# A change to a kernel

A Trainium2 kernel in raw Bass. Each change is traced through the code before it is run; then its result is given, and at the end why.

## The inputs

From the reference program:

~~~python
kernel_name = 'mk_gnn_resnorm_d1_gnn_r8_697fc6'
~~~

The reference program's inputs, by name, type and shape:

~~~text
x: float32 [6250, 256]
src: int32 [100000]
dst: int32 [100000]
L0_gnn_Wq: float32 [256, 256]
L0_gnn_bq: float32 [256]
L0_gnn_Wk: float32 [256, 256]
L0_gnn_bk: float32 [256]
L0_gnn_Wv: float32 [256, 256]
L0_gnn_bv: float32 [256]
L0_gnn_Wp: float32 [256, 256]
L0_gnn_bp: float32 [256]
L0_gnn_ln_g: float32 [256]
L0_gnn_ln_b: float32 [256]
L0_gnn_W1: float32 [1024, 256]
L0_gnn_b1: float32 [1024]
L0_gnn_W2: float32 [256, 1024]
L0_gnn_b2: float32 [256]
~~~

## The kernel

This version passes the check below. Parts that the changes do not touch are left out, as marked.

~~~python
import concourse.bass as bass
from concourse import mybir
from contextlib import ExitStack
P = 128
C, H = 256, 8
HD = C // H
HIDDEN = 4 * C
KC = C // P
FC = HIDDEN // P
ACC = C + H
TILES = 4
SLOTS = 8
HALF_TURN = SLOTS // 2
HALF = 16
WIN = 32
WINDOW_STARTS = (0, 10, 25, 41)
PAIR_TILES = 2 * TILES
# ... lines 18 to 25 left out
SB = 2 * P
X_SLOTS = 5
ST_SLOTS = 4
EARLY_Q = 2
CHECK_FROM = 3
# ... lines 31 to 44 stand in the diff
    PAIRS = BATCHES // 2
# ... lines 46 to 53 stand in the diff
    Q_UNITS = EARLY_Q + TURNS - 1
    Q_CHECKED = (PAIRS - 2) // 4
    ROWS = UNITS * SB
    KV_HALVES = sum(kv_halves(u) for u in range(UNITS))
    SUPERBLOCKS = -(-nodes // SB)
    FIRST_ROWS = nodes - (SUPERBLOCKS - 1) * SB
    WINDOWS = -(-nodes // P)
    CHECKED = PAIRS // 4
# ... lines 62 to 83 stand in the diff
                bases, out):
    f32, f32r, i32 = mybir.dt.float32, mybir.dt.float32r, mybir.dt.int32
    ALU, ACT, AX = mybir.AluOpType, mybir.ActivationFunctionType, mybir.AxisListType
    kv_dram = nc.dram_tensor("kv_rows", [KV_HALVES * P, 2 * C], f32).ap()
    q_dram = nc.dram_tensor("q_rows", [Q_UNITS * SB, C], f32).ap()
    agg_dram = nc.dram_tensor("agg_rows", [ROWS, ACC], f32).ap()
    ctx, early = ExitStack(), ExitStack()
    with ctx:
        def sb(name, shape, dt=f32, stack=ctx):
            return stack.enter_context(nc.sbuf_tensor(name, shape, dt))
        def sem(name):
            return ctx.enter_context(nc.semaphore(name))
        iota_row = sb("iota_row", [P, P])
        iota_col = sb("iota_col", [P, 1])
        ident = sb("ident", [P, P])
# ... lines 99 to 105 left out
        wqkv_in = sb("wqkv_in", [P, KC, 3 * C])
# ... lines 107 to 110 left out
        w2_sb = sb("w2_sb", [P, FC * C])
        bias_rows = sb("bias_rows", [2, 7 * C], f32r)
        lngb_sb = sb("lngb_sb", [P, KC, 2])
        b1_sb = sb("b1_sb", [P, FC])
        general_flag = sb("general_flag", [1, 1], i32)
        bases_sb = sb("bases_sb", [P, PAIRS + 1], i32)
        dloc = sb("dloc", [P, EDGE_COLS])
        base_rise = sb("base_rise", [P, PAIRS])
        carry_all = sb("carry_all", [P, PAIRS])
# ... lines 120 to 127 stand in the diff
        onehotT = sb("onehotT", [P, 4, 2 * P])
        onehot = sb("onehot", [P, 4, PAIR_TILES, WIN])
        qwin = sb("qwin", [P, 4, C])
        ev = sb("ev", [P, 2, PAIR_TILES, ACC])
        acc_sb = sb("acc_sb", [P, 2, ACC])
        agg_in = sb("agg_in", [P, 2, ACC])
# ... lines 134 to 141 left out
        hT = sb("hT", [P, KC, SB])
        hid = sb("hid", [P, FC, SB])
# ... lines 144 to 146 left out
        mv = sb("mv", [P, 4, 2])
        root = sb("root", [P, 4, 6])
# ... lines 149 to 162 stand in the diff
        xT_parts = sb("xT_parts", [P, 2, 2, KC, SB], f32r, early)
        kv_out = sb("kv_out", [P, ST_SLOTS, 2, 2 * C], f32, early)
        q_out = sb("q_out", [P, EARLY_Q, 2, C], f32, early)
        bq_sb = sb("bq_sb", [P, C], f32, early)
        early.close()
        kv = sb("kv", [P, SLOTS, TILES, 2 * C])
        prod = sb("prod", [P, PAIR_TILES * C])
        staged = sb("staged", [P, 2, ACC])
# ... lines 171 to 173 left out
        bank4 = ctx.enter_context(nc.psum_tensor("bank4", [P, 512], f32))
        bank5 = ctx.enter_context(nc.psum_tensor("bank5", [P, 512], f32))
        bank6 = ctx.enter_context(nc.psum_tensor("bank6", [P, 512], f32))
        bank7 = ctx.enter_context(nc.psum_tensor("bank7", [P, 512], f32))
# ... lines 178 to 189 left out
        s_bias = sem("bias_parts")
        s_lo = sem("bias_lo_row_in")
# ... lines 192 to 195 left out
        s_mm = sem("kv_projected")
# ... lines 197 to 199 left out
        s_kvst = [sem(f"kv_stored{t}") for t in range(ST_SLOTS)]
        s_qst = sem("q_stored")
        s_chk = sem("check_steps")
# ... lines 203 to 210 left out
        s_start = sem("window_starts_ready")
        s_dist = sem("distances_ready")
# ... lines 213 to 218 stand in the diff
        s_xgT = sem("x_rows_transposed")
        s_xgTc = sem("x_columns_copied")
        s_xkvm = sem("x_rows_projected")
        s_oh = sem("onehots_ready")
        s_ohT = sem("transposed_onehots_ready")
# ... lines 224 to 229 left out
        s_ev = sem("weighted_ready")
# ... lines 231 to 254 left out
        f_ev = sem("ffn1_biased")
# ... lines 256 to 269 left out
        g_ohT = sem("general_onehot_transposed")
# ... lines 271 to 291 left out
        def exists(n, count):
            return 0 <= n < count if isinstance(n, int) else True
        def turns(eng, body):
            for turn in range(LOOP_FROM):
                body(turn, turn // 2, turn % 2)
            if LOOPED:
                with eng.Fori(LOOP_FROM // 2, LOOP_FROM // 2 + LOOPED) as r:
                    body(2 * r, r, 0)
                    body(2 * r + 1, r, 1)
            for turn in range(LOOP_FROM + 2 * LOOPED, TURNS):
                body(turn, turn // 2, turn % 2)
        def gathered(n):
# ... lines 304 to 309 stand in the diff
            return min(4 * s + 3, PAIRS) if isinstance(s, int) else 4 * s + 3
        def general_tiles(eng, window_start=None, group_start=None, tile=None, window_end=None):
# ... lines 312 to 330 left out
        def gather_rows(rows, index):
            return nc.gpsimd.indirect_dma_start(
                out=rows, out_offset=None, in_=kv_dram,
                in_offset=bass.IndirectOffsetOnAxis(ap=index, axis=0))
# ... lines 335 to 342 left out
        def wv_transposes(bank=bank6):
# ... lines 344 to 348 left out
        def copy_wvT(bank=bank6):
            return nc.scalar.activation(wvT[:], bank[:], ACT.Copy)
        def bias_matmul(rows, col):
            cols = slice(col, col + rows.shape[1])
            nc.tensor.matmul(rows, one_rows[:], bias_rows[:, cols], start=True, stop=False)
# ... lines 354 to 361 left out
        def first_residual(x_rows=x_in):
            return nc.vector.tensor_tensor(x2[:], bank6[:].rearrange("p (a c) -> p a c", c=C), x_rows[:], ALU.add)
        def second_residual(x_rows=x_in):
# ... lines 365 to 376 left out
        def ffn1_pair(pair, bank=bank7):
# ... lines 378 to 384 left out
        def bias_pair(pair, bank=bank7):
# ... lines 386 to 392 left out
        def ffn2_part(fs, bank=bank6):
# ... lines 394 to 401 left out
        def output_sum(bank=bank6):
            return nc.vector.tensor_tensor(z[:], bank[:].rearrange("p (a c) -> p a c", c=C), xx[:], ALU.add)
        def moments(tiles, step):
            rows = [(i, x2[:, i] if i < 2 else z[:, i - 2]) for i in range(tiles.start, tiles.stop)]
# ... lines 406 to 423 left out
        def scale_rows(to, rows, first, tiles=range(2)):
# ... lines 425 to 437 left out
        def load_sums(s):
            stored, rows = node_rows(s, agg_dram, agg_in)
            return nc.sync.dma_start(rows, stored)
        def load_x(s, x_rows=x_in):
            stored, rows = node_rows(s, x, x_rows)
            return nc.sync.dma_start(rows, stored)
        def store_out(s):
            stored, rows = node_rows(s, out, y_out)
# ... lines 446 to 448 left out
        def _(sp):
# ... lines 450 to 465 left out
            sp.dma_start(bkv_sb[:], b_kv.broadcast_to([P, 2 * C])).then_inc(s_bq, 16)
            sp.dma_start(bq_sb[:], b_q.broadcast_to([P, C])).then_inc(s_bq, 16)
# ... lines 468 to 470 left out
            sp.dma_start(bases_sb[:], bases.broadcast_to([P, PAIRS + 1])).then_inc(s_dst, 16)
            sp.dma_start(x_src_sb[:], x_src).then_inc(s_xsrc, 16)
# ... lines 473 to 476 left out
            for u in range(UNITS):
                halves = kv_halves(u)
                sp.wait_ge(s_kvb, 2 * u + halves)
                sp.dma_start(kv_dram[u * SB:u * SB + halves * P, :].rearrange("(a p) n -> p a n", p=P),
                             kv_out[:, u % ST_SLOTS, 0:halves]).then_inc(s_kvst[u % ST_SLOTS], 16)
                if u < EARLY_Q:
                    sp.wait_ge(s_qb, u + 1)
                    sp.dma_start(q_dram[u * SB:(u + 1) * SB, :].rearrange("(a p) n -> p a n", p=P), q_out[:, u])\
                        .then_inc(s_qst, 16)
# ... lines 486 to 505 left out
            def load_next_rows(turn, t):
                sp.wait_ge(s_ohT, 4 * turn + 2 * t + 2)
# ... lines 508 to 560 left out
            def load_last_x(s):
                sp.wait_ge(f_x, 16 * s)
                sp.wait_ge(f_qst, 16 * (Q_UNITS - EARLY_Q))
# ... lines 564 to 572 left out
            def edges(turn, r, parity):
                for i in range(SLOTS):
# ... lines 575 to 578 left out
                    elif i == 0 and isinstance(turn, int) and turn > 0:
                        sp.wait_ge(f_qst, 16 * (Q_UNITS - EARLY_Q))
# ... lines 581 to 616 left out
            def general():
                sp.sem_inc(g_turn, 1)
                def window(w):
                    sp.wait_ge(g_turn, w * (HALVES * HALF) + 1)
                    sp.sem_inc(s_gate_sp, 1)
                    sp.dma_start(qwin[:, 0], q_dram[bass.ds(w * P, P), :]).then_inc(g_q, 16)
                def group(n, g):
                    sp.wait_ge(g_turn, n * HALF + 1)
                    sp.sem_inc(s_gate_sp, 1)
                    sp.dma_start(src_sb[:, 0], edge_src[:, bass.ds(g * HALF, HALF)]).then_inc(g_src, 16)
                    sp.dma_start(g_dst_sb[:], edge_dst[:, bass.ds(g * HALF, HALF)]).then_inc(g_dst, 16)
                def store(w):
                    sp.wait_ge(g_turn, (w + 1) * (HALVES * HALF) + 1)
                    sp.sem_inc(s_gate_sp, 1)
                    sp.dma_start(agg_dram[bass.ds(w * P, P), :], acc_sb[:, 0]).then_inc(g_st, 16)
# ... lines 632 to 647 left out
        def _(pool):
            nc.gpsimd.memset(ident[:], 0.0).then_inc(s_ident, 1)
# ... lines 650 to 661 left out
            for i in range(TILES):
# ... lines 663 to 668 left out
            pool.wait_ge(s_placer, TILES)
            nc.gpsimd.affine_select(out=ident[:], in_=ident[:], compare_op=ALU.not_equal, fill=1.0,
# ... lines 671 to 683 stand in the diff
            def edges(turn, r, parity):
                for i in range(SLOTS):
                    n = SLOTS * turn + i
# ... lines 687 to 689 left out
                    if i % 4 == 0:
                        pool.wait_ge(s_src[buffer], 16 * (r + 1))
# ... lines 692 to 698 stand in the diff
            def general():
                def group(n, g):
                    pool.wait_ge(g_src, 16 * (n + 1))
                def tile(m, n, i):
                    pool.wait_ge(g_turn, m + 1)
                    pool.sem_inc(s_gate_pool, 1)
                    gather_rows(kv[:, 0, 0, :], src_sb[:, 0, i:i + 1]).then_inc(g_kv[i], 16)
# ... lines 706 to 708 left out
        def _(pe):
# ... lines 710 to 728 left out
            for u in range(UNITS):
                if u:
                    pe.wait_ge(s_xlo, u + 1)
                for a in range(kv_halves(u)):
# ... lines 733 to 735 left out
                    if n == 0:
                        first_rows(quad[:, 0, :]).then_inc(s_mm, 1)
# ... lines 738 to 741 left out
                    ) for k in range(KC)]).then_inc(s_mm, 1)
# ... lines 743 to 749 left out
                for a in range(2):
                    rows = (bank4, bank5)[u % 2][:, a * C:(a + 1) * C]
# ... lines 752 to 761 left out
            def q_rows(p, slot, uses):
                pe.wait_ge(s_qwin[slot], 64 * uses)
                pe.wait_ge(s_ohT, p + 1)
                if exists(p - 1, PAIRS):
                    pe.wait_ge(s_prod, p)
                for odd in range(2):
                    for i in range(TILES):
                        rows = slice(WIN * i, WIN * (i + 1))
                        last = nc.tensor.matmul(quad[:, i, odd * C:(odd + 1) * C],
                                                onehotT[rows, slot, odd * P:(odd + 1) * P], qwin[rows, slot],
                                                start=True, stop=True)
                last.then_inc(s_qe, 1)
            def sums(p, slot):
                if exists(p - 1, PAIRS):
                    pe.wait_ge(s_accc, p)
                for odd in range(2):
                    if odd == 0 or is_last(p):
                        pe.wait_ge(s_ev, p + 1 + odd)
# ... lines 780 to 786 left out
            def project_q(turn):
# ... lines 788 to 790 left out
                for a in range(2):
                    bias_matmul(bank6[:, a * C:(a + 1) * C], 6 * C)
                    for k in range(KC):
# ... lines 794 to 813 stand in the diff
                    pe.wait_ge(f_qb, s + 2)
                if exists(s - 2, SUPERBLOCKS):
                    pe.wait_ge(f_z, s - 1)
                wv_transposes().then_inc(f_wvT, 1)
            def project_out(s):
                pe.wait_ge(f_wvTc, s + 1)
                if isinstance(s, int) and s == 0:
                    pe.wait_ge(s_wp, 16)
                out_projection().then_inc(f_y, 1)
            def transpose_h(s):
                pe.wait_ge(f_hn, s + 1)
                if exists(s - 1, SUPERBLOCKS):
                    pe.wait_ge(f_ev, 4 * s)
                h_transposes().then_inc(f_hTp, 1)
            def ffn1(s, pair, bank=bank7):
# ... lines 829 to 831 left out
                if pair > 0 and bank is bank7:
                    pe.wait_ge(f_ev, 4 * s + pair)
                ffn1_pair(pair, bank).then_inc(f_f1, 1)
# ... lines 835 to 846 left out
            def edges(turn, r, parity):
# ... lines 848 to 850 left out
                for j in range(HALF_TURN):
                    p = 4 * turn + j
                    q_rows(p + 1, (j + 1) % 4, turn + (j + 1) // 4 + 1)
                    if exists(p - 1, PAIRS):
                        sums(p - 1, (j + 3) % 4)
                    node_steps(turn, 2 * j)
                    if exists(p - 1, PAIRS):
# ... lines 858 to 868 stand in the diff
                    transpose_wv(turn - 1)
                if i == 3 and exists(turn - 1, SUPERBLOCKS):
# ... lines 871 to 877 left out
            def last_edges(turn):
# ... lines 879 to 886 left out
                pe.wait_ge(f_ev, 4 * a + 1)
# ... lines 888 to 892 left out
                pe.wait_ge(f_ev, 4 * a + 2)
# ... lines 894 to 901 left out
                ffn2_part(range(FC // 2, FC)).then_inc(f_f2, 1)
                transpose_h(b)
            def last_ffn1(s, pair, bank):
                pe.wait_ge(f_hT, s + 1)
                ffn1_pair(pair, quad[:, bank]).then_inc(f_f1, 1)
            pe.wait_ge(s_const, 9)
            pe.wait_ge(s_place, 2)
            pe.wait_ge(s_kvb, KV_HALVES)
            pe.wait_ge(s_qb, EARLY_Q)
# ... lines 911 to 919 stand in the diff
            pe.wait_ge(s_prod, PAIRS + 1)
            last_ffn1(s - 1, 0, 2)
            pe.wait_ge(f_wv, s + 1)
            pe.wait_ge(s_accc, PAIRS)
            wv_transposes(bank4).then_inc(f_wvT, 1)
# ... lines 925 to 929 left out
            pe.wait_ge(f_tail, FC // 2)
# ... lines 931 to 933 left out
            pe.wait_ge(f_tail, FC)
            ffn2_part(range(FC // 2, FC), bank4).then_inc(f_f2, 1)
            for pair in range(4):
                last_ffn1(s, pair, (2, 3, 0, 1)[pair])
            pe.wait_ge(s_ev, PAIRS + 1)
            pe.wait_ge(f_x2, s + 1)
            for a, bank in enumerate((bank5, bank6)):
                rows = bank[:, 0:C]
                bias_matmul(rows, 2 * C)
                for f in range(FC):
                    if a == 0:
                        pe.wait_ge(f_tail, FC + f + 1)
                    done = nc.tensor.matmul(rows, hid[:, f, a * P:(a + 1) * P], w2_sb[:, f * C:(f + 1) * C],
                                            start=False, stop=(f == FC - 1))
                done.then_inc(f_f2, 1)
# ... lines 949 to 960 stand in the diff
                    pe.sem_inc(s_gate_pe, 1)
                general_tiles(pe, window_start=window, tile=tile)
                def nodes(s):
# ... lines 964 to 974 left out
                    pe.wait_ge(g_node, done + 3 + FC)
                    ffn2_part(range(FC)).then_inc(g_node, 1)
# ... lines 977 to 979 left out
        def _(act):
            def x_high(u):
                act.wait_ge(s_x[u % X_SLOTS], 16 * (u // X_SLOTS + 1))
                if u >= 2:
                    act.wait_ge(s_mm, 2 * u - 2)
                    act.wait_ge(s_qm, min(u - 1, EARLY_Q))
                nc.scalar.activation(xT_parts[:, u % 2, 0], xT_sb[:, u % X_SLOTS], ACT.Copy).then_inc(s_xhi, 1)
            def weight_high(t):
                ks, cols = weight_part(t)
                act.wait_ge(s_w[t], 16)
                nc.scalar.activation(wqkv_sb[:, 0, ks, cols], wqkv_in[:, ks, cols], ACT.Copy).then_inc(s_whi, 1)
# ... lines 991 to 994 left out
            for u in range(1, UNITS):
                x_high(u)
                if u == min(BIAS_SPLIT[0], UNITS - 1):
                    act.wait_ge(s_rows, 16 * 3)
                    nc.scalar.activation(bias_rows[0:1], bias_in[:], ACT.Copy).then_inc(s_bias, 1)
            def transposed_onehots(p, slot, uses):
                act.wait_ge(s_drow[slot // 2], 16 * uses)
                if exists(p - 1, PAIRS):
                    act.wait_ge(s_ohT, p)
                nc.scalar.activation(distance[:], dst_rows[:, slot // 2, slot % 2 * 2 * P:(slot % 2 + 1) * 2 * P],
                                     ACT.Abs, bias=minus_start[:, bass.ds(p, 1)]).then_inc(s_dist, 1)
# ... lines 1006 to 1008 left out
                nc.scalar.activation(onehotT[:, slot], distance[:], ACT.Relu, scale=-1.0, bias=one_col[:])                    .then_inc(s_ohT, 1)
            def exponent(p, slot, tiles=slice(0, PAIR_TILES)):
                half = tiles.start // TILES
                act.wait_ge(s_clip, p + 1 + half)
                if exists(p - 1, PAIRS):
                    act.wait_ge(s_ev, p + half)
# ... lines 1015 to 1021 left out
            def stage(p, slot):
# ... lines 1023 to 1025 left out
                nc.scalar.activation(staged[:, slot % 2], bank4[:, 0:ACC], ACT.Copy).then_inc(s_stc, 1)
            def copy_sums(p, slot):
# ... lines 1028 to 1030 left out
                nc.scalar.activation(acc_sb[:, slot % 2], bank4[:, 0:ACC], ACT.Copy).then_inc(s_accc, 1)
            def select_carry(p, slot):
                nc.scalar.activation(place[:, slot % 2, 0:1], carry_all[:, bass.ds(p, 1)], ACT.Copy).then_inc(s_csel, 1)
            def copy_q(turn):
                act.wait_ge(f_qm, turn + 1)
# ... lines 1036 to 1059 stand in the diff
                    act.wait_ge(f_hTp, c)
                scale_rows(hn, x2, 0).then_inc(f_hn, 1)
# ... lines 1062 to 1076 left out
            def ffn1_bias(s, pair, bank=bank7):
# ... lines 1078 to 1080 left out
                bias_pair(pair, bank).then_inc(f_ev, 1)
            def gelu(s):
                act.wait_ge(f_ev, 4 * s + 4)
                gelu_hidden().then_inc(f_gelu, 1)
            def last_gelus(s, fs):
                act.wait_ge(f_f2, s)
                for f in fs:
                    act.wait_ge(f_f1, 4 * s + f // 2 + 1)
# ... lines 1089 to 1108 stand in the diff
                    scale_h(turn - 1)
            def late_steps(turn, i):
                if i == 4 and exists(turn - 2, SUPERBLOCKS):
# ... lines 1112 to 1114 left out
            def edges(turn, r, parity):
                if isinstance(turn, int) and turn == TURNS - 1:
# ... lines 1117 to 1134 left out
            def last_edges(turn):
# ... lines 1136 to 1152 left out
                act.wait_ge(f_ev, 4 * a + 4)
                gelu_hidden(range(FC // 2)).then_inc(f_half, 1)
# ... lines 1155 to 1157 left out
                gelu_hidden(range(FC // 2, FC)).then_inc(f_gelu, 1)
# ... lines 1159 to 1162 left out
            act.wait_ge(s_kvb, KV_HALVES)
            act.wait_ge(s_qb, EARLY_Q)
            act.wait_ge(s_const, 9)
            nc.scalar.activation(bank5[:, IOTA_COL:IOTA_COL + WIN], iota_row[:, 0:WIN], ACT.Copy).then_inc(s_iota, 1)
            act.wait_ge(s_start, 1)
            act.wait_ge(s_rise, 2)
# ... lines 1169 to 1175 stand in the diff
            act.wait_ge(f_wvT, s + 1)
            act.wait_ge(f_y, s)
            copy_wvT(bank4).then_inc(f_wvTc, 1)
            last_gelus(s - 1, range(2, FC))
# ... lines 1180 to 1182 left out
            last_gelus(s, range(FC))
# ... lines 1184 to 1188 left out
            def general():
                def tile(m, n, i):
                    act.wait_ge(g_ohT, m + 1)
                    nc.scalar.activation(onehotT[:, 0, 0:P], bank4[:, 0:P], ACT.Copy).then_inc(g_ohTc, 1)
# ... lines 1193 to 1196 left out
                def nodes(s):
# ... lines 1198 to 1206 left out
                    act.wait_ge(g_node, done + 2 + FC)
# ... lines 1208 to 1211 left out
        def _(dve):
# ... lines 1213 to 1216 left out
            def add_biases(u):
                for a in range(kv_halves(u)):
                    n = 2 * u + a
                    dve.wait_ge(s_mm, n + 1)
                    if a == 0 and u >= ST_SLOTS:
                        dve.wait_ge(s_kvst[u % ST_SLOTS], 16 * (u // ST_SLOTS))
# ... lines 1223 to 1227 left out
                nc.vector.tensor_tensor(q_out[:, u],
                                        (bank4, bank5)[u % 2][:].rearrange("p (a c) -> p a c", c=C),
                                        bq_sb[:].unsqueeze(1).broadcast_to([P, 2, C]), ALU.add).then_inc(s_qb, 1)
# ... lines 1231 to 1254 left out
            def check_step(k):
# ... lines 1256 to 1260 left out
                if k == 1:
                    dve.wait_ge(s_dloc, 1)
                    dve.wait_ge(s_placer, TILES)
                    for i in range(TILES):
                        nc.vector.memset(tile_start[:, :, i], float(WINDOW_STARTS[i])).then_inc(s_tstart, 1)
                    dve.wait_ge(s_tstart, TILES)
                    nc.vector.tensor_tensor(by_pair(dloc[:]), by_pair(dloc[:]),
                                            tile_start[:].rearrange("p h i -> p (h i)").unsqueeze(1)
                                            .broadcast_to([P, PAIRS, PAIR_TILES]), ALU.subtract).then_inc(s_dloc, 1)
# ... lines 1270 to 1282 left out
                if k == 5:
                    nc.vector.tensor_tensor(by_pair(beyond[:]), over_tiles(bases_sb[:, 1:PAIRS + 1]),
                                            by_pair(dst_sb[:]), ALU.subtract)
                    nc.vector.memset(parts[:, 2], -float(NO_NODE)).then_inc(s_chk, 1)
                if 6 <= k < 9:
                    dve.wait_ge(s_dloc, 2)
                    dve.wait_ge(s_chk, 1)
# ... lines 1290 to 1293 left out
                if k == 10:
                    copy_last_pair(2, dloc).then_inc(s_chk, 1)
                if k == 11:
                    dve.wait_ge(s_chk, 2)
# ... lines 1298 to 1300 left out
                    done.then_inc(s_chk, 3)
                if k == 12:
                    dve.wait_ge(s_chk, 5)
                    nc.vector.tensor_scalar(margins[:, 3:4], margins[:, 1:2], -1.0, float(WIN - 1), ALU.mult, ALU.add)\
                        .then_inc(s_chk, 1)
                    nc.vector.tensor_tensor(margins[:, 5:6], margins[:, 0:1], margins[:, 2:3], ALU.min)\
                        .then_inc(s_chk, 1)
                    dve.wait_ge(s_chk, 7)
                    nc.vector.tensor_tensor(margins[:, 4:5], margins[:, 3:4], margins[:, 5:6], ALU.min)\
                        .then_inc(s_chk, 1)
            def set_flag():
# ... lines 1312 to 1317 left out
                nc.vector.tensor_tensor(slack[:, PAIRS + CHECKED:PAIRS + CHECKED + Q_CHECKED], q_ends[:],
                                        bases_sb[0:1, 5:PAIRS:4], ALU.subtract).then_inc(s_chk, 1)
                nc.vector.tensor_reduce(least[:, 0:1], bank6[0:1, 0:P], AX.X, ALU.min).then_inc(s_chk, 1)
                dve.wait_ge(s_chk, 10)
                nc.vector.tensor_reduce(least[:, 1:2], slack[:], AX.X, ALU.min).then_inc(s_chk, 1)
                dve.wait_ge(s_chk, 11)
                nc.vector.tensor_tensor(least[:, 2:3], least[:, 0:1], least[:, 1:2], ALU.min).then_inc(s_chk, 1)
                dve.wait_ge(s_chk, 12)
# ... lines 1326 to 1337 left out
            for u in range(UNITS):
# ... lines 1339 to 1341 left out
                if u == min(BIAS_SPLIT[1], UNITS - 1):
                    dve.wait_ge(s_bias, 1)
                    nc.vector.tensor_tensor(bias_lo[:], bias_in[:], bias_rows[0:1].bitcast(f32), ALU.subtract)\
                        .then_inc(s_bias, 1)
# ... lines 1346 to 1348 left out
            def onehots(p, slot):
# ... lines 1350 to 1353 left out
                nc.vector.tensor_tensor(onehot[:, slot],
                                        dloc[:, bass.ds(p * PAIR_TILES, PAIR_TILES)].unsqueeze(2)
                                        .broadcast_to([P, PAIR_TILES, WIN]),
                                        bank5[:, IOTA_COL:IOTA_COL + WIN].unsqueeze(1)
                                        .broadcast_to([P, PAIR_TILES, WIN]),
                                        ALU.is_equal).then_inc(s_oh, 1)
            def products(p, slot, turn, halves=(0, 1)):
# ... lines 1361 to 1367 stand in the diff
                if exists(p - 1, PAIRS):
                    dve.wait_ge(s_score, p)
                nc.vector.tensor_tensor(prod[:, first * TILES * C:last * TILES * C]
                                        .rearrange("p (a i c) -> p a i c", i=TILES, c=C),
                                        kv[:, 2 * slot + first:2 * slot + last, :, 0:C],
                                        quad[:].rearrange("p i (a c) -> p a i c", c=C)[:, first:last],
                                        ALU.mult).then_inc(s_prod, 1)
            def scores(p, tiles=slice(0, PAIR_TILES)):
                dve.wait_ge(s_prod, p + 1 + tiles.start // TILES)
# ... lines 1377 to 1381 left out
            def clip(p, tiles=slice(0, PAIR_TILES)):
                dve.wait_ge(s_score, p + 1 + tiles.start // TILES)
# ... lines 1384 to 1388 left out
            def weight(p, slot, halves=(0, 1)):
# ... lines 1390 to 1392 left out
                nc.vector.tensor_tensor(ev[:, slot % 2, tiles, 0:C].rearrange("p i (h d) -> p i h d", d=HD),
# ... lines 1394 to 1398 left out
                                        ALU.mult).then_inc(s_ev, 1)
# ... lines 1400 to 1412 left out
            def residual(s, x_rows=x_in):
# ... lines 1414 to 1418 left out
                first_residual(x_rows).then_inc(f_x2, 1)
            def residual_twice(s, x_rows=x_in):
# ... lines 1421 to 1423 left out
                second_residual(x_rows).then_inc(f_xx, 1)
            def output(s, bank=bank6):
# ... lines 1426 to 1429 left out
                output_sum(bank).then_inc(f_z, 1)
# ... lines 1431 to 1532 left out
            for a, bank in enumerate((bank5, bank6)):
                tiles = slice(2 + a, 3 + a)
                dve.wait_ge(f_f2, s + 1 + a)
                nc.vector.tensor_tensor(z[:, a], bank[:, 0:C], xx[:, a], ALU.add).then_inc(f_z, 1)
# ... lines 1537 to 1539 left out
            def general():
# ... lines 1541 to 1552 left out
                def group(n, g):
                    dve.wait_ge(g_dst, 16 * (n + 1))
                    nc.vector.tensor_tensor(g_dloc[:], g_dst_sb[:], window_base[:].broadcast_to([P, HALF]),
# ... lines 1556 to 1562 stand in the diff
                    nc.vector.tensor_tensor(prod[:, 0:C], kv[:, 0, 0, 0:C], quad[:, 0, 0:C], ALU.mult)\
                        .then_inc(g_prod, 1)
# ... lines 1565 to 1610 left out
def kernel(**inputs):
# ... lines 1612 to 1617 left out
    fill = EDGE_COLS * P - EDGES
    src = np.concatenate([a["src"], np.zeros(fill, a["src"].dtype)])
    dst = np.concatenate([a["dst"], np.full(fill, NO_NODE, a["dst"].dtype)])
    order = np.arange(EDGE_COLS).reshape(PAIRS, TILES, 2).transpose(0, 2, 1).reshape(-1)
    tiles_dst = dst.reshape(EDGE_COLS, P)[order]
    rows_dst = np.full((TURNS * SLOTS, TILES, P), NO_NODE, dst.dtype)
    rows_dst[:BATCHES] = tiles_dst.reshape(BATCHES, TILES, P)
    firsts = np.minimum(np.arange(PAIRS) * PAIR_TILES * P, EDGES - 1)
    bases = np.concatenate([np.zeros(1, dst.dtype), dst[firsts[1:]], np.full(1, NODES - 1, dst.dtype)])
# ... lines 1627 to 1633 stand in the diff
        "wpT": a[p + "Wp"].T,
        "b_rows": np.concatenate([a[p + "bp"], a[p + "bp"], a[p + "b2"], a[p + "b2"], a[p + "bk"], a[p + "bv"],
                                  a[p + "bq"]])[None],
        "ln_gb": np.stack([a[p + "ln_g"], a[p + "ln_b"]], axis=1).reshape(KC, P, 2).transpose(1, 0, 2),
        "w1T": a[p + "W1"].T, "b1": a[p + "b1"].reshape(FC, P).T,
        "w2T": a[p + "W2"].T,
        "edge_src": np.concatenate([src.reshape(EDGE_COLS, P)[order].T, np.zeros((P, 4 * HALF), src.dtype)], axis=1),
        "edge_dst": tiles_dst.T,
# ... lines 1642 to 1653 left out
~~~

## The check

Each version is built for the chip and then run in the instruction-level simulator with its race detector on. The run must end, and the outputs must be finite and agree with the reference within bounds. A version can fail by a data race, a semaphore race, a deadlock, NaN or inf, wrong values, a read of memory that it has not written, or a refusal by the build. The simulator fills memory that was never written with NaN and refuses most reads of bytes that still belong to an earlier tile.

## Change 1, to the kernel above

~~~diff
--- before.py
+++ after.py
@@ -31,14 +31,15 @@
 CHECK_STEPS = 13
 BIAS_SPLIT = (14, 16, 18)
 X_TILE = TILES - 1
-EARLY_WORK, TURN_WORK = 1, 3
+X_FIRST = 3
+X_PAIRS = 7
 EX_COL = 0
 IOTA_COL = 2 * TILES * H
 GENERAL_STEPS = 15 + FC + 2 * NORM_STEPS
 def configure(nodes, edges):
     global NODES, EDGES, BATCHES, PAIRS, TURNS, HALVES, EDGE_COLS, FULL_TILES, REST
     global UNITS, ROWS, SUPERBLOCKS, FIRST_ROWS, WINDOWS, CHECKED, Q_UNITS, Q_CHECKED, LAST_TILES
-    global KV_HALVES, LOOPED, LOOP_FROM, X_FROM, X_TILES
+    global KV_HALVES, LOOPED, LOOP_FROM, X_FROM, X_TILES, X_EARLY
     NODES, EDGES = nodes, edges
     HALVES = -(-edges // (P * HALF))
     BATCHES = HALVES * HALF // TILES
@@ -46,8 +47,11 @@
     TURNS = -(-(BATCHES + 3) // SLOTS)
     LOOPED = max(TURNS - 7, 0) // 2
     LOOP_FROM = 6 if LOOPED else TURNS - 1
-    X_FROM = 4 if LOOPED else TURNS
-    X_TILES = [x_target(turn, first) for turn in range(TURNS) for first in x_work(turn)]
+    X_FROM = 2 if LOOPED else TURNS
+    X_EARLY = X_FIRST + X_PAIRS
+    X_TILES = [(0, 0, 3), (0, 1, 2), (0, 1, 3)]
+    X_TILES += [divmod(2 * p + 5, SLOTS) + (X_TILE,) for p in range(X_PAIRS)]
+    X_TILES += [(turn + 1, 1, X_TILE) for turn in range(TURNS) if x_turn(turn)]
     EDGE_COLS = BATCHES * TILES
     FULL_TILES, REST = divmod(edges, P)
     UNITS = max(-(-(nodes + STORE_ROWS) // SB), EARLY_Q)
@@ -62,22 +66,23 @@
     LAST_TILES = FULL_TILES - (PAIRS - 1) * PAIR_TILES
 def kv_halves(u):
     return 1 if u * SB + P >= NODES else 2
-def x_work(turn):
-    if not isinstance(turn, int) or X_FROM <= turn < LOOP_FROM + 2 * LOOPED:
-        return (TURN_WORK,)
-    return (EARLY_WORK, TURN_WORK) if turn < 2 else ()
-def x_target(turn, first):
-    return (turn, 7) if first == EARLY_WORK else (turn + 1, 1)
-def x_slots(turn):
+def x_turn(turn):
+    return not isinstance(turn, int) or X_FROM <= turn < LOOP_FROM + 2 * LOOPED
+def x_early(turn, j):
+    p = 4 * turn + j if isinstance(turn, int) else X_PAIRS
+    return X_FIRST + p if p < X_PAIRS else None
+def x_tiles(turn, i):
     if not isinstance(turn, int):
-        return (1,)
-    return tuple(i for t, i in X_TILES if t == turn)
+        return (X_TILE,) if i == 1 else ()
+    return tuple(t for u, b, t in X_TILES if (u, b) == (turn, i))
 def x_index(turn, i):
-    return X_TILES.index((turn, i)) if isinstance(turn, int) else turn + (X_TILES.index((LOOP_FROM, i)) - LOOP_FROM)
+    if not isinstance(turn, int):
+        return turn + (x_index(LOOP_FROM, i) - LOOP_FROM)
+    return max(k for k, (u, b, t) in enumerate(X_TILES) if (u, b) == (turn, i))
 def kv_done(turn, i):
     if isinstance(turn, int):
-        return sum(16 * (TILES - (i in x_slots(u))) for u in range(turn + 1))
-    each = 16 * (TILES - (i in x_slots(turn)))
+        return sum(16 * (TILES - len(x_tiles(u, i))) for u in range(turn + 1))
+    each = 16 * (TILES - len(x_tiles(turn, i)))
     return turn * each + (kv_done(LOOP_FROM, i) - LOOP_FROM * each)
 configure(6250, 100000)
 def gnn_program(nc, xT, x, x_src, w_qkvT, b_kv, b_q, wpT, b_rows, ln_gb, w1T, b1, w2T, edge_src, edge_dst, edge_dstT,
@@ -120,8 +125,9 @@
         margins = sb("margins", [P, 6])
         least = sb("least", [1, 4])
         slack = sb("slack", [1, PAIRS + CHECKED + Q_CHECKED])
-        xg = sb("xg", [P, len(X_TILES), C])
+        xg = sb("xg", [P, max(len(X_TILES) - X_EARLY, 1), C])
         xgT = sb("xgT", [P, KC, P])
+        x_src_sb = sb("x_src_sb", [P, len(X_TILES)], i32)
         src_sb = sb("src_sb", [P, 4, HALF], i32)
         dst_rows = sb("dst_rows", [P, 2, HALF_TURN * P], i32)
         distance = sb("distance", [P, 2 * P])
@@ -149,14 +155,12 @@
         window_base = sb("window_base", [P, 1])
         g_dst_sb = sb("g_dst_sb", [P, HALF], i32)
         g_dloc = sb("g_dloc", [P, HALF])
-        g_onehot = sb("g_onehot", [P, P])
         bias_in = sb("bias_in", [1, 7 * C], f32, early)
         bias_lo = sb("bias_lo", [1, 7 * C], f32r, early)
         dst_sb = sb("dst_sb", [P, EDGE_COLS], i32, early)
         beyond = sb("beyond", [P, EDGE_COLS], f32, early)
         parts = sb("parts", [P, 3, PAIR_TILES + 1], f32, early)
         tile_start = sb("tile_start", [P, 2, TILES], f32, early)
-        x_src_sb = sb("x_src_sb", [P, len(X_TILES)], i32, early)
         wqkv_sb = sb("wqkv_sb", [P, 2, KC, 3 * C], f32r, early)
         bkv_sb = sb("bkv_sb", [P, 2 * C], f32, early)
         xT_sb = sb("xT_sb", [P, X_SLOTS, KC, SB], f32, early)
@@ -213,6 +217,7 @@
         s_qwin = [sem(f"q_window_in{t}") for t in range(4)]
         s_kv = [sem(f"kv_in{t}") for t in range(SLOTS)]
         s_xsrc = sem("x_sources_in")
+        s_xe = sem("early_x_rows_in")
         s_xg = sem("x_rows_in")
         s_xrow = sem("x_tile_copied")
         s_xkv = sem("x_kv_ready")
@@ -304,6 +309,10 @@
             if not isinstance(n, int) or n < SLOTS:
                 return TILES
             return sum((n // 2 * PAIR_TILES + 2 * t + n % 2) * P < EDGES for t in range(TILES))
+        def x_rows(k):
+            if k >= X_EARLY:
+                return xg[:, k - X_EARLY]
+            return hid[:, k] if k < FC else z[:, k - FC]
         def is_last(p):
             return isinstance(p, int) and p == PAIRS - 1
         def pairs_needed(s):
@@ -671,13 +680,13 @@
                                     base=0, pattern=[[-1, P]], channel_multiplier=1).then_inc(s_const, 1)
             pool.wait_ge(s_xsrc, 16)
             for k in range(len(X_TILES)):
-                pool.wait_ge(s_mm, min(4 + 15 * k // 8, KV_HALVES))
+                pool.wait_ge(s_mm, min(4 + 11 * k // 8, KV_HALVES))
                 nc.gpsimd.indirect_dma_start(
-                    out=xg[:, k, :], out_offset=None, in_=x,
-                    in_offset=bass.IndirectOffsetOnAxis(ap=x_src_sb[:, k:k + 1], axis=0)).then_inc(s_xg, 16)
+                    out=x_rows(k), out_offset=None, in_=x,
+                    in_offset=bass.IndirectOffsetOnAxis(ap=x_src_sb[:, k:k + 1], axis=0))\
+                    .then_inc(s_xe if k < X_EARLY else s_xg, 16)
             pool.wait_ge(s_chk, 8)
             pool.wait_ge(s_lo, 16)
-            pool.wait_ge(s_xg, 16 * len(X_TILES))
             for t in range(min(ST_SLOTS, UNITS)):
                 pool.wait_ge(s_kvst[t], 16 * (-(-(UNITS - t) // ST_SLOTS)))
             pool.wait_ge(s_qst, 16 * EARLY_Q)
@@ -692,7 +701,7 @@
                     if exists(n - SLOTS, BATCHES):
                         pool.wait_ge(s_ev, 4 * turn + (i // 2 - 3))
                     pool.sem_inc(s_gate_pool, 1)
-                    for t in range(X_TILE if i in x_slots(turn) else gathered(n)):
+                    for t in range(gathered(n) - len(x_tiles(turn, i))):
                         col = (i % 4) * TILES + t
                         gather_rows(kv[:, i, t, :], src_sb[:, buffer, col:col + 1]).then_inc(s_kv[i], 16)
             turns(pool, edges)
@@ -794,20 +803,29 @@
                         last = nc.tensor.matmul(bank6[:, a * C:(a + 1) * C], xq_sb[:, k, a * P:(a + 1) * P],
                                                 wqkv_in[:, k, 0:C], start=False, stop=(k == KC - 1))
                 last.then_inc(f_qm, 1)
-            def transpose_x(turn, first):
-                if exists(turn - 2, SUPERBLOCKS):
-                    pe.wait_ge(f_ev, 4 * (turn - 1))
-                k = x_index(*x_target(turn, first))
-                pe.wait_ge(s_xrow, k + 1)
+            def transpose_x(k, rows, bank=bank7, col=0):
                 for j in range(KC):
-                    last = nc.tensor.transpose(bank7[:, j * P:(j + 1) * P], distance[:, j * P:(j + 1) * P], ident[:])
+                    last = nc.tensor.transpose(bank[:, col + j * P:col + (j + 1) * P], rows[:, j * P:(j + 1) * P], ident[:])
                 last.then_inc(s_xgT, 1)
-            def project_x(turn, first):
-                pe.wait_ge(s_xgTc, x_index(*x_target(turn, first)) + 1)
-                bias_matmul(bank7[:], 4 * C)
+            def project_x(k, columns, bank=bank7):
+                pe.wait_ge(s_xgTc, k + 1)
+                bias_matmul(bank[:], 4 * C)
                 for j in range(KC):
-                    last = nc.tensor.matmul(bank7[:], xgT[:, j], wqkv_in[:, j, C:3 * C], start=False, stop=(j == KC - 1))
+                    last = nc.tensor.matmul(bank[:], columns[:, j], wqkv_in[:, j, C:3 * C], start=False,
+                                            stop=(j == KC - 1))
                 last.then_inc(s_xkvm, 1)
+            def first_x_tiles():
+                pe.wait_ge(s_xe, 16 * X_EARLY)
+                transpose_x(0, x_rows(0), bank7, 0)
+                transpose_x(1, x_rows(1), bank7, SB)
+                transpose_x(2, x_rows(2), bank4, 0)
+                pe.wait_ge(s_bias, 2)
+                pe.wait_ge(s_lo, 16)
+                project_x(0, hT[:, :, 0:P])
+                project_x(1, hT[:, :, P:SB], bank4)
+                q_rows(0, 0, 1)
+                pe.wait_ge(s_xkv, 1)
+                project_x(2, xgT)
             def transpose_wv(s):
                 pe.wait_ge(f_wv, s + 1)
                 if exists(s + 1, Q_UNITS - EARLY_Q):
@@ -858,11 +876,20 @@
                         merge(p - 1, j + 3)
                     node_steps(turn, 2 * j + 1)
             def node_steps(turn, i):
-                for first in x_work(turn):
-                    if i == first + 1:
-                        transpose_x(turn, first)
-                    if i == first + 2:
-                        project_x(turn, first)
+                early_x = x_early(turn, i // 2)
+                if early_x and i % 2 == 0:
+                    pe.wait_ge(s_xkv, early_x)
+                    transpose_x(early_x, x_rows(early_x))
+                if early_x and i % 2 == 1:
+                    project_x(early_x, xgT)
+                if i == 4 and x_turn(turn):
+                    if exists(turn - 2, SUPERBLOCKS):
+                        pe.wait_ge(f_ev, 4 * (turn - 1))
+                    k = x_index(turn + 1, 1)
+                    pe.wait_ge(s_xrow, k - X_EARLY + 1)
+                    transpose_x(k, distance)
+                if i == 5 and x_turn(turn):
+                    project_x(x_index(turn + 1, 1), xgT)
                 if i == 1 and exists(turn, Q_UNITS - EARLY_Q):
                     project_q(turn)
                 if i == 2 and exists(turn - 1, SUPERBLOCKS):
@@ -911,9 +938,7 @@
             pe.wait_ge(s_chk, 8)
             nc.tensor.transpose(bank6[0:1, 0:P], margins[:, 4:5], ident[:]).then_inc(s_chkT, 1)
             pe.wait_ge(s_iota, 1)
-            q_rows(0, 0, 1)
-            pe.wait_ge(s_bias, 2)
-            pe.wait_ge(s_lo, 16)
+            first_x_tiles()
             pe.wait_ge(s_chk, 11)
             turns(pe, edges)
             s = SUPERBLOCKS - 1
@@ -949,12 +974,12 @@
             def general():
                 def tile(m, n, i):
                     pe.wait_ge(g_oh, m + 1)
-                    nc.tensor.transpose(bank4[:, 0:P], g_onehot[:], ident[:]).then_inc(g_ohT, 1)
+                    nc.tensor.transpose(bank4[:, 0:P], distance[:, 0:P], ident[:]).then_inc(g_ohT, 1)
                     pe.wait_ge(g_ohTc, m + 1)
                     nc.tensor.matmul(quad[:, 0, 0:C], onehotT[:, 0, 0:P], qwin[:, 0], start=True, stop=True)\
                         .then_inc(g_qe, 1)
                     pe.wait_ge(g_ev, m + 1)
-                    nc.tensor.matmul(bank5[:, 0:ACC], g_onehot[:], ev[:, 0, 0], start=True, stop=True)\
+                    nc.tensor.matmul(bank5[:, 0:ACC], distance[:, 0:P], ev[:, 0, 0], start=True, stop=True)\
                         .then_inc(g_acc, 1)
                 def window(w):
                     pe.wait_ge(g_q, 16 * (w + 1))
@@ -1036,24 +1061,38 @@
                 if exists(turn - 1, Q_UNITS - EARLY_Q):
                     act.wait_ge(f_qst, 16 * turn)
                 nc.scalar.activation(q_next[:].rearrange("p a c -> p (a c)"), bank6[:], ACT.Copy).then_inc(f_qb, 1)
-            def copy_x_rows(turn, first):
-                act.wait_ge(s_ohT, 4 * turn + first // 2 + 3)
-                k = x_index(*x_target(turn, first))
-                nc.scalar.activation(distance[:], xg[:, bass.ds(k, 1), :].rearrange("p k n -> p (k n)"),
+            def copy_x_rows(turn):
+                k = x_index(turn + 1, 1)
+                act.wait_ge(s_ohT, 4 * turn + 4)
+                if isinstance(turn, int) and turn == X_FROM:
+                    act.wait_ge(s_xg, 16 * (len(X_TILES) - X_EARLY))
+                nc.scalar.activation(distance[:], xg[:, bass.ds(k - X_EARLY, 1), :].rearrange("p k n -> p (k n)"),
                                      ACT.Copy).then_inc(s_xrow, 1)
-            def copy_x_columns(turn, first):
-                k = x_index(*x_target(turn, first))
+            def copy_x_columns(k):
                 act.wait_ge(s_xgT, k + 1)
-                if exists(k - 1, len(X_TILES)):
-                    act.wait_ge(s_xkvm, k)
+                act.wait_ge(s_xkvm, k)
                 nc.scalar.activation(xgT[:].rearrange("p k n -> p (k n)"), bank7[:, 0:KC * P], ACT.Copy)\
                     .then_inc(s_xgTc, 1)
-            def copy_x_kv(turn, first):
-                to, i = x_target(turn, first)
-                act.wait_ge(s_xkvm, x_index(to, i) + 1)
-                if exists(to - 1, TURNS):
-                    act.wait_ge(s_ev, 4 * (to - 1) + i // 2 + 1)
-                nc.scalar.activation(kv[:, i, X_TILE, :], bank7[:], ACT.Copy).then_inc(s_xkv, 1)
+            def copy_x_kv(k, batch, tile, bank=bank7):
+                turn, i = batch
+                act.wait_ge(s_xkvm, k + 1)
+                if exists(turn - 1, TURNS):
+                    act.wait_ge(s_ev, 4 * (turn - 1) + i // 2 + 1)
+                nc.scalar.activation(kv[:, i, tile, :], bank[:], ACT.Copy).then_inc(s_xkv, 1)
+            def first_x_tiles():
+                act.wait_ge(s_xgT, 2)
+                nc.scalar.activation(hT[:].rearrange("p k (a n) -> p a k n", n=P),
+                                     bank7[:].rearrange("p (a k n) -> p a k n", k=KC, n=P), ACT.Copy).then_inc(s_xgTc, 2)
+                act.wait_ge(s_xgT, 3)
+                nc.scalar.activation(xgT[:].rearrange("p k n -> p (k n)"), bank4[:, 0:KC * P], ACT.Copy)\
+                    .then_inc(s_xgTc, 1)
+                act.wait_ge(s_chk, 8)
+                act.wait_ge(s_lo, 16)
+                for t in range(min(ST_SLOTS, UNITS)):
+                    act.wait_ge(s_kvst[t], 16 * (-(-(UNITS - t) // ST_SLOTS)))
+                act.wait_ge(s_qst, 16 * EARLY_Q)
+                for k, (turn, i, tile) in enumerate(X_TILES[0:X_FIRST]):
+                    copy_x_kv(k, (turn, i), tile, (bank7, bank4, bank7)[k])
             def norm_h(c):
                 act.wait_ge(f_ln, NORM_STEPS * (c + 1))
                 if exists(c - 1, SUPERBLOCKS):
@@ -1089,20 +1128,23 @@
                     nc.scalar.activation(hid[:, f], quad[:, (2, 3, 0, 1)[f // 2], f % 2 * SB:(f % 2 + 1) * SB],
                                          ACT.Gelu, bias=b1_sb[:, f:f + 1]).then_inc(f_tail, 1)
             def node_steps(turn, i):
-                for first in x_work(turn):
-                    if i == first + 2:
-                        copy_x_kv(turn, first)
+                early_x = x_early(turn, i // 2)
+                if early_x and i % 2 == 1:
+                    copy_x_kv(early_x, X_TILES[early_x][0:2], X_TILE)
+                if i == 5 and x_turn(turn):
+                    copy_x_kv(x_index(turn + 1, 1), (turn + 1, 1), X_TILE)
                 if i == 1 and exists(turn, Q_UNITS - EARLY_Q):
                     copy_q(turn)
                 if i == 2 and exists(turn - 1, SUPERBLOCKS):
                     copy_wv(turn - 1)
                 if i <= 3 and exists(turn - 2, SUPERBLOCKS):
                     ffn1_bias(turn - 2, i)
-                for first in x_work(turn):
-                    if i == first:
-                        copy_x_rows(turn, first)
-                    if i == first + 1:
-                        copy_x_columns(turn, first)
+                if i == 3 and x_turn(turn):
+                    copy_x_rows(turn)
+                if early_x and i % 2 == 0:
+                    copy_x_columns(early_x)
+                if i == 4 and x_turn(turn):
+                    copy_x_columns(x_index(turn + 1, 1))
                 if i == 7 and exists(turn - 3, SUPERBLOCKS):
                     norm_out(turn - 1)
                 if i == 7 and exists(turn - 1, SUPERBLOCKS):
@@ -1169,7 +1211,7 @@
             act.wait_ge(s_place, 2)
             for p in range(2):
                 transposed_onehots(p, p, 1)
-            act.wait_ge(s_xg, 16 * len(X_TILES))
+            first_x_tiles()
             turns(act, edges)
             s = SUPERBLOCKS - 1
             last_gelus(s - 1, range(2))
@@ -1361,7 +1403,7 @@
                 for odd in halves:
                     i = 2 * slot + odd
                     dve.wait_ge(s_kv[i], kv_done(turn, i) - 16 * (TILES - gathered(SLOTS * turn + i)))
-                    if i in x_slots(turn):
+                    if x_tiles(turn, i):
                         dve.wait_ge(s_xkv, x_index(turn, i) + 1)
                 first, last = halves[0], halves[-1] + 1
                 dve.wait_ge(s_qe, p + 1)
@@ -1556,7 +1598,7 @@
                                             ALU.subtract).then_inc(g_loc, 1)
                     dve.wait_ge(g_loc, n + 1)
                 def tile(m, n, i):
-                    nc.vector.tensor_tensor(g_onehot[:], g_dloc[:, i:i + 1].broadcast_to([P, P]), iota_row[:],
+                    nc.vector.tensor_tensor(distance[:, 0:P], g_dloc[:, i:i + 1].broadcast_to([P, P]), iota_row[:],
                                             ALU.is_equal).then_inc(g_oh, 1)
                     dve.wait_ge(g_kv[i], 16 * (n + 1))
                     dve.wait_ge(g_qe, m + 1)
@@ -1627,7 +1669,7 @@
     arrays = {
         "xT": np.concatenate([x.T, np.zeros((C, (Q_UNITS + 1) * SB - NODES), x.dtype)], axis=1),
         "x": x,
-        "x_src": src.reshape(EDGE_COLS, P)[order][[(SLOTS * turn + i) * TILES + X_TILE for turn, i in X_TILES]].T,
+        "x_src": src.reshape(EDGE_COLS, P)[order][[(SLOTS * turn + i) * TILES + t for turn, i, t in X_TILES]].T,
         "w_qkvT": np.concatenate([a[p + "Wq"], a[p + "Wk"], a[p + "Wv"]], axis=0).T,
         "b_kv": np.concatenate([a[p + "bk"], a[p + "bv"]])[None],
         "b_q": a[p + "bq"][None],
~~~

### Trace

1. The hunks in order.
 - Constants and `configure`: `X_FIRST = 3`, `X_PAIRS = 7`, `X_FROM = 2`, `X_EARLY = 10`, and `X_TILES` becomes triples (turn, batch, tile).
 - Helpers: `x_turn`, `x_early`, `x_tiles`, `x_index`, `kv_done`.
 - Buffers: `xg` resized; `x_src_sb` moves from `early` to `ctx`; `g_onehot` is dropped.
 - Semaphore `s_xe` is added, and `x_rows(k)` maps early tiles onto `hid` and `z`.
 - Pool: gather targets and gating, the `s_xg` wait removed, and the kv gather count changed.
 - PE: `transpose_x`, `project_x`, new `first_x_tiles` (bank7, bank4, `hT`, `xgT`), `node_steps`, and general `distance`.
 - ACT: `copy_x_rows`, `copy_x_columns`, `copy_x_kv`, new `first_x_tiles`, `node_steps`.
 - DVE: products wait on `x_tiles`; the general one-hot goes in `distance`. Host: `x_src` columns.

2. Numbers. For 100000 edges HALVES = 49, BATCHES = 196, PAIRS = 98, TURNS = 25, LOOPED = 9 and LOOP_FROM = 6, so the loop covers turns 6 to 23. X_TILES holds (0,0,3), (0,1,2), (0,1,3). Next come 2p+5 = 5, 7, ..., 17, giving (0,5), (0,7), (1,1), (1,3), (1,5), (1,7), (2,1). Then (3,1) to (24,1) come from turns 2 to 23. That is 3 + 7 + 22 = 32.

3. Index check. (3,1) has index 10, so `x_index(turn,1)` = turn + 7 from turn 2 on. Symbolically, index(6,1) = 13 and 13 − 6 = 7, which agrees. `copy_x_rows` at turn 2 uses k = 10 and `xg` slot 0; turn 23 uses k = 31 and slot 21, with 22 slots allocated. Closed.

4. `kv_done` for batch 1: turn 0 gathers 2 tiles (32) and each later turn 48. At turn 6 this is 32 + 6·48 = 320, and the symbolic form gives 6·48 + 320 − 288 = 320. Pool issues `gathered(n) - len(x_tiles(turn, i))`: 3 tiles for (0,0), 2 for (0,1), leaving tiles 3 and 2, 3 to the projections. The counts match.

5. Space. `xg` falls from 24 to 22 rows of 1 KiB, `g_onehot` frees 512 bytes, and `x_src_sb` adds 128 bytes to the permanent part. The total shrinks, so no refusal comes from here.

6. Do the removed Pool wait and the moved buffer leave a hazard? The gathers read `x_src_sb`, now outside the reused early region, so kv gathers cannot overwrite their indices. Early rows are read after `pe.wait_ge(s_xe, 16 * X_EARLY)`, 160, which is all ten DMAs. Later rows are read after `act.wait_ge(s_xg, 16 * (len(X_TILES) - X_EARLY))`, all 22, at turn 2, which runs unrolled. Both are full counts.

7. Can `hid` or `z` be overwritten before the early transposes read them? Tiles 3 to 6 are transposed in turn 0 and tiles 7 to 9 in turn 1. `ffn1_bias(turn - 2, i)` first runs in turn 2, fed by later PE work, and `z` follows ffn2. The printed order is safe; the hidden lines around `z` cannot be judged.

8. `first_x_tiles`, PE side. Transposes 0 and 1 go to bank7 columns 0:256 and 256:512, and transpose 2 goes to bank4 columns 0:256. Each increments `s_xgT` by one. `project_x(0, hT[:, :, 0:P])` then writes bank7, and `project_x(1, hT[:, :, P:SB], bank4)` writes all of bank4.

9. ACT side. After `s_xgT` ≥ 2 the first copy reads bank7, writes both halves of `hT`, and ends `.then_inc(s_xgTc, 2)`. After `s_xgT` ≥ 3 the second copy reads `bank4[:, 0:KC * P]` into `xgT` and increments `s_xgTc` to 3.

10. Does `project_x(1)` wait until ACT has read bank4? Its gate is `pe.wait_ge(s_xgTc, k + 1)` with k = 1, hence 2. The first copy raises the count from 0 to 2 at once. The wait therefore passes while the second copy, the reader of bank4, may be pending or running. Next, `bias_matmul(bank[:], 4 * C)` with `start=True` writes bank4 columns 0:512, overlapping the 0:256 being read.

11. Does another wait supply the missing order? Before `project_x(0)` PE waits `s_bias` ≥ 2 and `s_lo` ≥ 16. `s_lo` is raised by a DMA, and `s_bias` is raised in the preamble, by ACT's bias copy and DVE's subtraction. Neither follows the bank4 copy. `project_x(0)` waits `s_xgTc` ≥ 1, met by the same bank7 copy. `q_rows(0, 0, 1)` and `s_xkv` ≥ 1 come only after `project_x(1)`. PE queue order protects PE's own accesses to bank4 here and says nothing about ACT. The suspicion holds.

12. Would elapsed time save it? The matmuls of `project_x(0)` separate the two, and the ACT copy may usually finish first, but no semaphore makes that so. The Trainium skill's PSUM page says TensorE writes and ScalarE reads of one bank and quadrant at the same time are not arbitrated and raise a collision. If the write came first, `xgT` would also hold wrong columns for tile 2. An ordering-based detector sees a PE write and an ACT read of the same bank with no path between them.

13. The rest of that function. `project_x(2, xgT)` waits `s_xgTc` ≥ 3 and `s_xkv` ≥ 1, so bank7 is read by copy 0 first. The final `copy_x_kv(1)` reads bank4 after `s_xkvm` ≥ 2. The next early tile waits `s_xkv` ≥ 3, before `sums` first uses bank4 in turn 0, j = 1. No cycle: ACT's copy 0 needs only `s_xkvm` ≥ 1 and preamble stores.

14. Later turns. Early tile k waits `s_xkv` ≥ k before bank7 is transposed into, and `copy_x_columns` waits `s_xkvm` ≥ k before replacing `xgT`. For (1,1), k = 5, ACT waits `s_ev` ≥ 1 before writing kv in turn 0, j = 2; for (2,1), k = 9, it waits 5 in turn 1, j = 2. Both are earlier pairs, so these progress. In the general path `distance[:, 0:P]` replaces `g_onehot` with the same shape and handshakes.

15. Weighing. Indices, counts, space and DMA waits hold. The single printed fault is the bank4 write of `project_x(1)` against the ACT read for tile 2: the +2 increment satisfies a wait that should cover the third copy as well. It occurs once, before the first turn, and is unordered on every schedule. The forecast is a data race on bank4 reported before any output is compared.

Verdict before the run: it fails with a data race (chance of passing: 6 in 100).

### Result

The version failed with a data race.

~~~text
PsumBankConflict: PSUM bank conflict (core 0): PE WRITE(bank4) and the earlier Activation READ(bank4) both use PSUM bank 4, partitions 0-31, and nothing orders them: the earlier instruction is Activation instruction #36 and engine PE is only synchronized with Activation instructions through #35.
Prior Instruction I-6523 : ACT Activation wait:S[x_rows_transposed]>=3 out=[dt.float32@xgT_set:[[256, 128], [1, 256]]] in=[dt.float32@bank4_set:[[512, 128], [1, 256]], 0, 1, 0] func=ActivationFunctionType.Copy  update:S[x_columns_copied]++1
Current Instruction I-4486 :  PE Matmult wait:S[x_columns_copied]>=2 out=[dt.float32@bank4_set:[[512, 128], [1, 512]]] in=[dt.float32r@bias_rows_set+1024:[[1792, 2], [1, 512]], dt.float32r@one_rows_set:[[128, 2], [1, 128]]] start_tensor_calc=True stop_tensor_calc=False tile_size=(32, 128) tile_position=(0, 0) 
~~~

## Trying a fix

Step 10 found it. The message's PE write is the `bias_matmul` of `project_x(1, hT[:, :, P:SB], bank4)`, passed at `x_columns_copied` >= 2; Activation #36 is the `xgT` copy that raises the count to 3. PE must wait for 3 before that call. The other printed calls need no change.

~~~diff
--- before.py
+++ after.py
@@ -823,4 +823,5 @@
                 pe.wait_ge(s_lo, 16)
                 project_x(0, hT[:, :, 0:P])
+                pe.wait_ge(s_xgTc, X_FIRST)
                 project_x(1, hT[:, :, P:SB], bank4)
                 q_rows(0, 0, 1)
~~~

The wait for 3 counts both ACT copies, +2 and +1, so the bank4 read is finished before the write. ACT needs only the three transposes for them, and PE issues those before it waits, so no cycle arises. No count or buffer changes. The remaining risk is a second conflict hidden behind this one, likely at left-out lines around `z`, bank7 or the reused early region. The printed handshakes for those close, so a pass is likelier. Chance of passing: 83 in 100.

The patched version passed the check.

The pass confirms that the wait for 3 removes the conflict and that no other fault fails the check; the patched version was not run on a chip. The patch cures the fault. The overlap that it forbids, of the tile 1 projection with ACT's copy of bank4 into `xgT`, was the fault itself. The same wait could stand inside `project_x`, for calls given `bank4`. The try's "The printed handshakes for those close" says too much: the waits around `z` and the reused early region are not all printed, so for those the try rested on left-out lines.

## Why change 1 failed

The rule comes from the PSUM page of the Trainium skill: accesses by different engines are to be ordered by bank and quadrant (by bank is the simple version), so a wait guarding reuse of a bank must not pass before that bank's own reader has finished. Counting the reader's increment, or one ordered after it, does that. Before the change every x tile used bank7 and had its own copy with +1, so `project_x` at k + 1 waited for both its data and its bank's reader. After it, the projection of tile 1 writes bank4, whose reader is the copy for tile 2, while its wait still stops at 2.

By the same page, a TensorE write overlapping a ScalarE read in one bank and quadrant raises `PSUM_COLLISION` and spoils data, so a run on the chip could end in that error with wrong data whenever the two overlap (not run).

The trace in hindsight. The forecast was right, and step 10 decided it.

Step 13 is false in "needs only `s_xkvm` ≥ 1 and preamble stores": ACT also waits `s_chk` ≥ 8 and `s_lo` ≥ 16 before `copy_x_kv`. No printed line makes those depend on the projections, and PE itself waits for both earlier, so its conclusion stands. Two labels also slip without changing the argument: step 13's "final `copy_x_kv(1)`" is followed by `copy_x_kv` for k = 2, and step 15's "third copy" is the second ACT copy, the one for tile 2.

The patched version's pass settles step 7's open doubt about `z` for the check's inputs. Steps 7 and 11 lean on left-out lines for `z` and for what raises `s_lo`.

To carry over. When one copy drains two tiles and raises a shared counter by two, recheck every wait at the lower counts: a wait for tile k's data need not cover a later reader of the bank that tile's matmul will overwrite.
